# Flamingo-style block: context mixing, quantized feed-forward, cross-attention, and quantized output layer

A Trainium2 kernel in raw Bass, and a series of changes to it. Each change is traced through the code, then its result is given.

The kernel gives each engine its own instruction stream and orders the streams by named semaphores; `Chain.link` makes an engine wait for its own previous instruction. After context mixing, 16 token tiles of four chunks each pass through the feed-forward part, while a delayed query path runs beside it: `q_full` scales the projection in `bank[7]` into `QF`, and `q_bias` brings the biased form `QB` into `QALL`. Attention then runs over four batches of four head groups, with scores and sums in PSUM banks and normalized outputs in `OALL`. A last pipeline takes two tiles per unit through rounding to integers, two projections, a normalization and the final addition into `X`. The arena `B` is laid out again for the later phases, so its buffers reuse bytes of the earlier ones.

## The inputs

The reference program's inputs, by name, type and shape:

~~~text
x: float32 [4, 512, 512]
ctx_2048: float32 [4, 512, 512]
g_xattn: float32 [2]
g_ffn: float32 [2]
L0_xattn_w: float32 [512]
L0_xattn_u: float32 [512]
L0_ffn_w1: float32 [2048, 512]
L0_ffn_w2: float32 [2048, 512]
L0_ffn_w3: float32 [512, 2048]
L1_xattn_wq: float32 [512, 512]
L1_xattn_bq: float32 [512]
L1_xattn_wkv: float32 [1024, 512]
L1_xattn_bkv: float32 [1024]
L1_xattn_wp: float32 [512, 512]
L1_xattn_bp: float32 [512]
L1_ffn_gamma: float32 [512]
L1_ffn_W: float32 [512, 512]
~~~

## The kernel

This version passes the check below. Parts that the changes do not touch are left out, as marked.

~~~python
from contextlib import ExitStack
import concourse.bass as bass
from concourse import mybir
F32 = mybir.dt.float32
F16 = mybir.dt.float16
ALU = mybir.AluOpType
ACT = mybir.ActivationFunctionType
AX = mybir.AxisListType
P = 128
BATCH, SEQ, D = 4, 512, 512
TOK = BATCH * SEQ // P
TB = SEQ // P
DB = D // P
FF = 2048
FB = FF // P
FC = FF // 512
GS = 64
NG = 512 // GS
HEADS, DH = 16, 32
HG = P // DH
SCALE = DH ** -0.5
RND = 12582912.0
XUP = 1024.0
WUP = 256.0
LN_EPS = 1e-5
def up_to(eng, sem, value):
    if isinstance(value, int) and value <= 0:
        return
    eng.wait_ge(sem, value)
class Chain:
    def __init__(self, eng, sem):
        self.eng, self.sem, self.base, self.n = eng, sem, 0, 0
    def link(self, ins):
        ins.then_inc(self.sem, 1)
        self.n += 1
        self.eng.wait_ge(self.sem, self.base + self.n)
    def turn(self, per_turn, k):
        self.before, self.per_turn = self.base + self.n, per_turn
        self.base, self.n = self.before + per_turn * k, 0
    def turns_over(self, turns):
        assert self.n == self.per_turn, (self.n, self.per_turn)
        self.base, self.n = self.before + turns * self.per_turn, 0
def flamingo_kernel(nc, x, ctx_2048, g_xattn, g_ffn, w, u, w1, w2, w3, wq, bq, wkv, bkv, wp, bp, gamma, wl, out):
    stack = ExitStack()
    with stack:
        def sb(name, shape, dt):
            return stack.enter_context(nc.sbuf_tensor(name, shape, dt))
        def sem(name):
            return stack.enter_context(nc.semaphore(name))
# ... lines 50 to 58 left out
        X = sb("X", [P, TOK, D], F32)
        WQT = sb("WQT", [P, DB, D], F16)
        WPT = sb("WPT", [P, DB, D], F16)
        WLT = sb("WLT", [P, DB, D], F16)
# ... lines 63 to 70 left out
        W_, U_, BQ, BK = vec[:, 0:4], vec[:, 4:8], vec[:, 8:12], vec[:, 12:16]
        TG = vec[:, 16:20]
        NWP, UP = vec[:, 20:24], vec[:, 24:28]
        DEC, US, UM = vec[:, 28:32], vec[:, 32:36], vec[:, 36:40]
        ABSM, SWQP, RWQP = vec[:, 40:48], vec[:, 48:56], vec[:, 56:64]
        vrows = sb("vrows", [4 * DB, P], F32)
        ffs = sb("ffs", [P, 16], F32)
        PART, MEAN = ffs[:, 0:4], ffs[:, 4:8]
# ... lines 79 to 89 left out
        A = sb("A", [P, 24576], F16)
# ... lines 91 to 97 left out
        NB = 51200
        B = sb("B", [P, NB], F16)
        used = [0]
        def part(count, dt, pat=None, **kw):
            n16 = count * (2 if dt == F32 else 1)
            a = B[:, used[0]:used[0] + n16]
            used[0] += n16
            assert used[0] <= NB, used[0]
            if dt == F32:
                a = a.bitcast(F32)
            return a.rearrange(pat, **kw) if pat else a
        WKVH = part(DB * 2 * D, F16, "p (k c) -> p k c", k=DB)
        WKVL = part(DB * 2 * D, F16, "p (k c) -> p k c", k=DB)
        CTX = part(TB * D, F32, "p (t d) -> p t d", t=TB)
        XN = part(TB * D, F32, "p (t d) -> p t d", t=TB)
        VT = part(DB * SEQ, F32, "p (k s) -> p k s", k=DB)
        CH = part(DB * SEQ, F16, "p (k s) -> p k s", k=DB)
        CL = part(DB * SEQ, F16, "p (k s) -> p k s", k=DB)
# ... lines 116 to 118 left out
        E = [T32[:, 0, :], T32[:, 1, :]]
        ER, FT, EV, SUMW, SUMV, IOTA, UE0, UEV = (T32[:, n, :] for n in range(2, 10))
        UE = [UE0, part(512, F32)]
        YT = part(512, F32)
        JUNK = part(512, F32)
        KF = part(512, F32)
        KHL = [part(2 * 512, F16, "p (h s) -> p h s", h=2) for _ in range(2)]
        VO = [part(512, F32) for _ in range(2)]
        ints = [XN[:, 0:2, :].rearrange("p t d -> p (t d)").bitcast(F16).rearrange("p (k d) -> p k d", k=DB),
                XN[:, 2:4, :].rearrange("p t d -> p (t d)").bitcast(F16).rearrange("p (k d) -> p k d", k=DB),
                CH]
        wl_raw = VT
        used[0] = 0
        PXN, PT, PD = part(512, F32), part(512, F32), part(512, F32)
        PHL = part(1024, F16, "p (h d) -> p h d", h=2)
        XQT = [part(1024, F16, "p (n t) -> p n t", t=P) for _ in range(2)]
        SAb = [part(512, F32) for _ in range(2)]
        Tb = [part(512, F32) for _ in range(2)]
        Db = [part(512, F32) for _ in range(2)]
        HLb = [part(1024, F16, "p (h d) -> p h d", h=2) for _ in range(FC)]
        HT = [part(1024, F16, "p (n t) -> p n t", t=P) for _ in range(FC)]
        gsm = part(64, F32, "p (n g) -> p n g", g=NG)
        at = used[0]
        KS = A[:, 0:8192].rearrange("p (h s) -> p h s", h=HEADS)
        QS = A[:, 8192:16384].rearrange("p (h s) -> p h s", h=HEADS)
        PR = [A[:, 16384 + 1024 * n:16384 + 1024 * (n + 1)].bitcast(F32) for n in range(8)]
        QALL = part(2 * DB * TOK * P, F16, "p (h k s) -> p h k s", h=2, k=DB)
        LX, LI = part(D, F32), part(D, F16)
        LT = part(D, F16, "p (k t) -> p k t", k=DB)
        SXB, DIAG = part(P, F32), part(P, F32)
        QF, QB = part(D, F32, "p (k t) -> p k t", k=DB), part(D, F32, "p (k t) -> p k t", k=DB)
        QM, QSC, QR = part(4, F32), part(4, F32), part(4, F32)
        VB = part(TB * D, F32, "p (t d) -> p t d", t=TB)
        NMX = part(16, F32, "p (t j) -> p t j", t=TB)
        NHL = part(32, F16, "p (t h j) -> p t h j", t=TB, h=2)
        CT = part(512, F16)
        OT, SM = part(512, F32), part(512, F32)
        RDEN = part(16, F32)
        sc3 = part(64, F32, "p (n t) -> p n t", t=TB)
        FV, FR, ZM, ZAM, ZR, ZSC = (sc3[:, n, 0:2] for n in range(6))
        OM, OSC, OR, OST = (part(TOK, F32) for _ in range(4))
        used[0] = 0
        OALL = part(TOK * D, F32, "p (t d) -> p t d", t=TOK)
        ACC = [part(SEQ, F32) for _ in range(HG)]
        assert used[0] <= at
        used[0] = at
        OI = part(2 * D, F16, "p (t d) -> p t d", t=2)
        OIT = part(2 * D, F16, "p (n t) -> p n t", t=P)
        RO = part(2 * D, F32, "p (t d) -> p t d", t=2)
        Z = part(2 * D, F32, "p (t d) -> p t d", t=2)
        ZI = part(2 * D, F16, "p (t d) -> p t d", t=2)
        ZT = part(2 * D, F16, "p (n t) -> p n t", t=P)
        k_dram = nc.dram_tensor("k_parts", (BATCH, 2, D, SEQ), F16, kind="Internal").ap()
        v_dram = nc.dram_tensor("v_rows", (BATCH, SEQ, D), F32, kind="Internal").ap()
        bank = [stack.enter_context(nc.psum_tensor(f"bank{n}", [P, 512], F32)) for n in range(8)]
# ... lines 174 to 204 left out
        kv_in, q_in = [sem(f"kv_in{g}") for g in range(DB)], [sem(f"q_in{g}") for g in range(DB)]
        ks_ones, row_ps, row_max, c_parts, c_ps, ct_ready, c_in = (
            sem("ks_ones"), sem("row_ps"), sem("row_max"), sem("c_parts"), sem("c_ps"), sem("ct_ready"), sem("c_in"))
        acc_done, sum_ps, x_biased = sem("acc_done"), sem("sum_ps"), sem("x_biased")
        st_ps, exp_done, pv_tile, ot_ready, sm_ready = sem("st_ps"), sem("exp_done"), sem("pv_tile"), sem("ot_ready"), sem("sm_ready")
        o_ps, s_ps, den_ready, o_norm = sem("o_ps"), sem("s_ps"), sem("den_ready"), sem("o_norm")
        osc_ready, o_rounded, oi_ready, oi_ps, oit_out = sem("osc_ready"), sem("o_rounded"), sem("oi_ready"), sem("oi_ps"), sem("oit_out")
        w_ps, ro_ready, ro_scaled, x3_ready, st4, f_ready = sem("w_ps"), sem("ro_ready"), sem("ro_scaled"), sem("x3_ready"), sem("st4"), sem("f_ready")
        zs_ready, z_rounded, zi_ready, zi_ps, zt_out = sem("zs_ready"), sem("z_rounded"), sem("zi_ready"), sem("zi_ps"), sem("zt_out")
        z_ps, z_added = sem("z_ps"), sem("z_added")
        out_done = sem("out_done")
        NSMALL = 9
        T_GROUPS = ([(wkv_hi, WKVH, g) for g in range(4)] + [(wkv_lo, WKVL, g) for g in range(4)]
                    + [(ints[n].rearrange("p k d -> p (k d)"), t, g) for n, t in enumerate((WQT, WPT, WLT)) for g in range(2)])
        bank_rows = lambda g: bank16[g % 4].rearrange("p (t k r) -> p k t r", t=2, k=DB)
        turned_rows = lambda g: T_GROUPS[g][1][:, :, 256 * T_GROUPS[g][2]:256 * T_GROUPS[g][2] + 256].rearrange(
            "p k (t r) -> p k t r", t=2)
        UNITS = TOK // 2
        LAG = 3
        def pipeline(eng, step):
            for s in range(LAG):
                step(s, lambda u: 0 <= u < UNITS)
            with eng.Fori(LAG, UNITS) as s:
                step(s, lambda u: True)
            for s in range(UNITS, UNITS + LAG):
                step(s, lambda u: 0 <= u < UNITS)
        def batches(eng, turn_):
            turn_(0, True, False)
            with eng.Fori(1, BATCH - 1) as b:
                turn_(b, False, False)
            turn_(BATCH - 1, False, True)
        def there(u):
            return not isinstance(u, int) or u >= 0
        def following(b, g):
            return (b, g + 1) if g < DB - 1 else (b + 1, 0)
        def x_turned(eng, k, a):
            eng.wait_ge(xT_in[a], (k + 1) * 16)
        def preceding(b, g):
            return (b, g - 1) if g else (b - 1, DB - 1)
        block = stack.enter_context(nc.Block())
        @block.sync
        def _(sp):
# ... lines 247 to 349 left out
            batches(sp, feed)
            def store(s, live):
                if live(s - LAG):
                    u = s - LAG
                    sp.wait_ge(z_added, u + 1)
                    sp.dma_start(out_rows[:, bass.ds(u * 2, 2), :], X[:, bass.ds(u * 2, 2), :]).then_inc(out_done, 16)
            pipeline(sp, store)
            sp.wait_ge(out_done, 16 * UNITS)
        @block.gpsimd
        def _(pool):
# ... lines 360 to 371 left out
            for b in range(BATCH):
# ... lines 373 to 376 left out
                step.link(nc.gpsimd.tensor_tensor(shift[:, cols], mv[:, cols, 0], rs[:, cols], ALU.mult))
                nc.gpsimd.tensor_scalar(shift[:, cols], shift[:, cols], -1.0, 0.0, ALU.mult, ALU.add).then_inc(rstd_ready, 1)
            pool.wait_ge(vec_act, 2)
            def low_context(b, k):
# ... lines 381 to 383 left out
                if k == 0:
                    up_to(pool, val_ps, DB * b)
                nc.gpsimd.tensor_tensor(CL[:, k, :], VT[:, k, :], CH[:, k, :], ALU.subtract).then_inc(ctx_lo, 1)
            def weights(b, k):
                s = b * DB + k
# ... lines 389 to 397 left out
            def mix(b, first, last):
                for k in range(DB):
# ... lines 400 to 414 left out
                    nc.gpsimd.tensor_tensor(KHL[k % 2][:, 1, :], KF, KHL[k % 2][:, 0, :],
                                            ALU.subtract).then_inc(key_lo, 1)
                    pool.wait_ge(ratio_ready, s + 1)
                    up_to(pool, yT_ps, s)
# ... lines 419 to 426 left out
            def prep(i):
# ... lines 428 to 430 left out
                step.link(nc.gpsimd.tensor_tensor(nm1[:, 0:1], mv1[:, 0, 0:1], rs1[:, 0:1], ALU.mult))
                nc.gpsimd.tensor_tensor(sh1[:, 0:1], held[:, 1:2], nm1[:, 0:1], ALU.subtract).then_inc(rstd2, 1)
            def prep_lo(i):
                pool.wait_ge(xhl, i + 1)
                pool.wait_ge(xhi, i + 1)
                nc.gpsimd.tensor_tensor(PHL[:, 1, :], PD, PHL[:, 0, :], ALU.subtract).then_inc(xlo, 1)
            def lo_part(i, j):
                c = FC * i + j
                pool.wait_ge(d_done, c + 1)
                pool.wait_ge(hi_done, c + 1)
                up_to(pool, hT_in[j], i * 16)
                nc.gpsimd.tensor_tensor(HLb[j][:, 1, :], Db[j % 2], HLb[j][:, 0, :], ALU.subtract).then_inc(lo_done, 1)
            def q_rstd(u):
                pool.wait_ge(st3, u + 1)
                step.link(nc.gpsimd.tensor_tensor(rs1[:, 1:2], mv1[:, 1, 1:2], eps[:, 0:1], ALU.add))
                step.link(nc.gpsimd.tensor_tensor(rs1[:, 1:2], rs1[:, 1:2], half[:, 0:1], ALU.pow))
                step.link(nc.gpsimd.tensor_tensor(nm1[:, 1:2], mv1[:, 1, 0:1], rs1[:, 1:2], ALU.mult))
                nc.gpsimd.tensor_tensor(sh1[:, 1:2], held[:, 1:2], nm1[:, 1:2], ALU.subtract).then_inc(rstd3, 1)
            def q_diag(u):
                pool.wait_ge(qs3, u + 1)
                up_to(pool, sx_ps, u)
                nc.gpsimd.tensor_tensor(DIAG, id32[:, :], QSC[:, 0:1].to_broadcast([P, P]), ALU.mult).then_inc(diag3, 1)
            def q_low(u):
                pool.wait_ge(q_hi, u + 1)
                nc.gpsimd.tensor_tensor(held[:, 0:1], held[:, 1:2], held[:, 1:2], ALU.add)
                cols = bass.ds(u * P, P)
                nc.gpsimd.tensor_tensor(QALL[:, 1, :, cols], QB, QALL[:, 0, :, cols], ALU.subtract).then_inc(q_lo, 1)
            prep(0)
            prep(1)
            prep_lo(0)
            def tiles(k, last):
                for a in range(2):
                    i = 2 * k + a
                    for j in range(FC):
                        if j == 0 and there(i - 3):
                            q_diag(i - 3)
                        if j == 1 and not (last and a == 1):
                            x_turned(pool, k, a)
                            prep_lo(i + 1)
                        if j == 1 and not last:
                            prep(i + 2)
                        if j == 2 and there(i - 2):
                            q_rstd(i - 2)
                        if j == 2 and there(i - 4):
                            q_low(i - 4)
                        lo_part(i, j)
# ... lines 477 to 495 left out
            def add_weights(b, first, last):
                for g in range(DB):
                    n = b * DB + g
                    for t in (1, 2):
                        for j in range(HG):
# ... lines 501 to 505 left out
                            nc.gpsimd.tensor_tensor(ACC[j], PR[j] if t == 1 else ACC[j], PR[(HG * t + j) % 8],
                                                    ALU.add).then_inc(acc_done, 1)
                    rows = X[:, bass.ds(n, 1), :].rearrange("p a d -> p (a d)")
                    nc.gpsimd.tensor_tensor(rows, rows, bp_all[:, :], ALU.add).then_inc(x_biased, 1)
            batches(pool, add_weights)
            pool.wait_ge(x_biased, TOK)
            def out_step(s, live):
                if live(s - 2):
                    pool.wait_ge(st4, s - 1)
                    nc.gpsimd.tensor_tensor(FR, FV, half[:, 0:2], ALU.pow).then_inc(f_ready, 1)
                if live(s - 1):
                    u = s - 1
                    pool.wait_ge(ro_ready, u + 1)
                    on_both = lambda v: v[:, :].rearrange("p (a d) -> p a d", a=1).to_broadcast([P, 2, D])
                    nc.gpsimd.tensor_tensor(RO, RO, on_both(swp_all), ALU.mult).then_inc(ro_scaled, 1)
                    pool.wait_ge(ro_scaled, u + 1)
                    nc.gpsimd.tensor_tensor(held[:, 0:1], held[:, 1:2], held[:, 1:2], ALU.add)
                    rows = X[:, bass.ds(u * 2, 2), :]
                    nc.gpsimd.tensor_tensor(rows, rows, RO, ALU.add).then_inc(x3_ready, 1)
            pipeline(pool, out_step)
        @block.scalar
        def _(act):
            step = Chain(act, act_step)
            act.wait_ge(wkv_in, 16)
            nc.scalar.activation(wkv_hi, wkv_raw, ACT.Copy, scale=WUP).then_inc(wkv_hi_done, 1)
            act.wait_ge(vec_dve, 1)
            nc.scalar.activation(vec[:, 28:40], vec[:, 28:40], ACT.Exp).then_inc(vec_act, 1)
            nc.scalar.activation(TG, TG, ACT.Tanh).then_inc(vec_act, 1)
            act.wait_ge(wl_in, 16)
            nc.scalar.activation(T32[:, 2:6, :], wl_raw, ACT.Abs, accum_out=PART[:, 3:4]).then_inc(wl_sum, 1)
# ... lines 536 to 629 left out
            def prep_hi(i):
                act.wait_ge(xhl, i + 1)
                nc.scalar.copy(PHL[:, 0, :], PD).then_inc(xhi, 1)
# ... lines 633 to 636 left out
            def round_up(c, q):
                act.wait_ge(t_done, c + 1)
                act.wait_ge(silu_done, c + 1)
                nc.scalar.activation(bank[q][:, :], Tb[q], ACT.Copy, bias=RND).then_inc(u_done, 1)
            def high(i, j):
                act.wait_ge(d_done, FC * i + j + 1)
                up_to(act, hT_in[j], i * 16)
                nc.scalar.copy(HLb[j][:, 0, :], Db[j % 2]).then_inc(hi_done, 1)
            def q_norm(u):
                act.wait_ge(rstd3, u + 1)
                up_to(act, li3, u)
                nc.scalar.activation(LX, row(u), ACT.Identity, bias=sh1[:, 1:2], scale=rs1[:, 1:2]).then_inc(lx_done, 1)
            def q_round(u):
                act.wait_ge(qs3, u + 1)
                nc.scalar.activation(LX, LX, ACT.Copy, bias=RND, scale=QR[:, 0:1]).then_inc(rnd3, 1)
            def q_operands(u):
                act.wait_ge(sx_ps, u + 1)
# ... lines 654 to 657 left out
            def q_bias(u):
# ... lines 659 to 664 left out
                act.wait_ge(qb_ready, u + 1)
                nc.scalar.copy(QALL[:, 0, :, bass.ds(u * P, P)], QB).then_inc(q_hi, 1)
            prep_norm(0)
            prep_round(0)
# ... lines 669 to 671 left out
            def tiles(k, last):
                for a in range(2):
                    i = 2 * k + a
                    more = not (last and a == 1)
                    for j in range(FC):
                        c = FC * i + j
                        if j == 0 and there(i - 3):
                            q_round(i - 3)
                        if more and j == 0:
                            prep_round(i + 1)
                        if more and j == 1:
                            x_turned(act, k, a)
                            prep_hi(i + 1)
                        if j == 1 and there(i - 4):
                            q_bias(i - 4)
                        if j == 2 and not last:
                            prep_norm(i + 2)
                        if j == 3 and there(i - 2):
                            q_norm(i - 2)
                        if j == 3 and there(i - 3):
                            q_operands(i - 3)
                        round_up(c, j % 2)
                        if more or j < FC - 1:
                            silu(c + 1, (j + 1) % 2)
                        high(i, j)
# ... lines 697 to 714 left out
            def c_out(b, g):
                n = b * DB + g
                act.wait_ge(c_ps, n + 1)
                up_to(act, c_in, n * 32)
                nc.scalar.copy(CT[0:8, :], bank16[4][0:8, 0:512]).then_inc(ct_ready, 1)
            def ot_out(b, g):
                n = b * DB + g
                act.wait_ge(pv_tile, n * TB + TB)
                up_to(act, o_ps, n)
                nc.scalar.copy(OT, bank[6][:, :]).then_inc(ot_ready, 1)
            def attend(b, first, last):
                for g in range(DB):
                    n = b * DB + g
                    for t in range(TB):
                        if t == 0 and not (first and g == 0):
                            ot_out(*preceding(b, g))
                        up_to(act, pv_tile, n * TB + t - 1)
                        for j in range(HG):
                            if t == TB - 1 and j == 2 and not (last and g == DB - 1):
                                c_out(*following(b, g))
                            if t == 1:
                                up_to(act, sum_ps, n)
                            else:
                                up_to(act, acc_done, n * 8 + (j - 3 if t == 0 else j + 1))
                            act.wait_ge(st_ps, n * 16 + HG * t + j + 1)
                            nc.scalar.activation(PR[(HG * t + j) % 8], bank[2 + j % 2][:, :], ACT.Exp,
                                                 scale=SCALE).then_inc(exp_done, 1)
            c_out(0, 0)
            batches(act, attend)
            ot_out(BATCH - 1, DB - 1)
            def out_step(s, live):
                if live(s):
                    for t in range(2):
                        row = OALL[:, bass.ds(s * 2 + t, 1), :].rearrange("p a d -> p (a d)")
                        last = nc.scalar.activation(row, row, ACT.Copy, bias=RND, scale=OR[:, bass.ds(s * 2 + t, 1)])
                    last.then_inc(o_rounded, 1)
                if live(s - 1):
                    act.wait_ge(w_ps, s)
                    up_to(act, x3_ready, s - 1)
                    for t in range(2):
                        last = nc.scalar.activation(RO[:, t, :], bank[t][:, :], ACT.Copy,
                                                    scale=OST[:, bass.ds((s - 1) * 2 + t, 1)])
                    last.then_inc(ro_ready, 1)
                if live(s - 3):
                    act.wait_ge(zi_ps, s - 2)
                    up_to(act, z_ps, s - 3)
                    nc.scalar.copy(ZT.rearrange("p n t -> p (n t)"), bank16[5]).then_inc(zt_out, 1)
                if live(s):
                    act.wait_ge(oi_ps, s + 1)
                    up_to(act, w_ps, s)
                    nc.scalar.copy(OIT.rearrange("p n t -> p (n t)"), bank16[4]).then_inc(oit_out, 1)
                if live(s - 2):
                    act.wait_ge(zs_ready, s - 1)
                    for t in range(2):
                        last = nc.scalar.activation(Z[:, t, :], Z[:, t, :], ACT.Copy, bias=RND, scale=ZR[:, t:t + 1])
                    last.then_inc(z_rounded, 1)
            act.wait_ge(osc_ready, 1)
            pipeline(act, out_step)
        @block.tensor
        def _(pe):
            mm, turn = nc.tensor.matmul, nc.tensor.transpose
            pe.wait_ge(consts_set, 4)
            pe.wait_ge(small_in, 16 * NSMALL)
            turn(bank[6][:, 0:4 * DB], vrows[:, :], id32[0:4 * DB, 0:4 * DB]).then_inc(vec_ps, 1)
            for g, (src, _, n) in enumerate(T_GROUPS):
                if g == 0:
                    pe.wait_ge(wkv_hi_done, 1)
# ... lines 782 to 909 left out
            def tiles(k, first, last):
                for a in range(2):
                    i = 2 * k + a
                    for j in range(FC):
                        up(i, j, k, a, FC * i + j)
                        if j == 0 and there(i - 4):
                            q_project(i - 4)
                        if j == 2 and there(i - 3):
                            q_turn(i - 3)
                        if not (first and a == 0):
                            down(i - 1, j, 1 - a)
# ... lines 921 to 991 left out
            ORDER = ("r r r v r a s r s r s s",
# ... lines 993 to 995 left out
            def attend(b, first, last):
                for g in range(DB):
                    opening, closing = first and g == 0, last and g == DB - 1
                    n = 0
                    for t in range(TB):
                        j = 0
                        for what in ORDER[t].split():
                            if what == "r":
                                if not closing:
                                    rows(*following(b, g), n)
                                n += 1
                            elif what == "s":
                                scores(b, g, t, j)
                                j += 1
                            elif what == "v" and t:
                                weigh(b, g, t - 1)
                            elif what == "v" and not opening:
                                weigh(*preceding(b, g), TB - 1)
                            elif what in "aod" and not opening:
                                {"a": sum_weights, "o": o_turn, "d": sum_turn}[what](*preceding(b, g))
                            elif what == "c" and not closing:
                                c_turn(*following(b, g))
# ... lines 1018 to 1044 left out
            def out_step(s, live):
                if live(s - 3):
                    u = s - 3
                    pe.wait_ge(zi_ready, u + 1)
                    up_to(pe, zt_out, u)
                    turn_pair(bank16[5], ZI, zi_ps)
                if live(s):
                    pe.wait_ge(oi_ready, s + 1)
                    up_to(pe, oit_out, s)
                    turn_pair(bank16[4], OI, oi_ps)
                if live(s - 3):
                    pe.wait_ge(zt_out, u + 1)
                    up_to(pe, z_added, u)
                    project(2, ZT, WLT, z_ps)
                if live(s):
                    pe.wait_ge(oit_out, s + 1)
                    up_to(pe, ro_ready, s)
                    project(0, OIT, WPT, w_ps)
            pipeline(pe, out_step)
        @block.vector
        def _(dve):
# ... lines 1066 to 1077 left out
            def stats(i):
                nc.vector.bn_stats(st[:, bass.ds(i, 1), :], X[:, bass.ds(i, 1), :])
# ... lines 1080 to 1132 left out
            def residual(b, k):
                dve.wait_ge(yT_ps, b * DB + k + 1)
                rows = X[:, bass.ds(b * TB, TB), k * P:k * P + P]
                stt(rows, bank[3][:, :].rearrange("p (t c) -> p t c", t=TB), TG[:, 0:1], rows,
                    ALU.mult, ALU.add).then_inc(mixed, 1)
            def mix(b, first, last):
                for k in range(DB):
# ... lines 1140 to 1142 left out
                    up_to(dve, uev_ready, s)
                    tt(EV, E[k % 2], VT[:, k, :], ALU.mult).then_inc(ev_ready, 1)
                    nc.vector.tensor_tensor_scan(SUMW, DEC[:, k:k + 1].to_broadcast([P, SEQ]), E[k % 2], 0.0,
                                                 ALU.mult, ALU.add)
                    dve.wait_ge(ev_ready, s + 1)
                    nc.vector.tensor_tensor_scan(SUMV, DEC[:, k:k + 1].to_broadcast([P, SEQ]), EV, 0.0,
                                                 ALU.mult, ALU.add).then_inc(scans_done, 1)
                    dve.wait_ge(scans_done, s + 1)
                    dve.wait_ge(ue_ready, s + 1)
# ... lines 1152 to 1155 left out
                    link(nc.vector.tensor_copy(UEV[:, 0:1], VT[:, k, 0:1]))
                    recip(UE[k % 2], UE[k % 2]).then_inc(ratio_ready, 1)
                    if not (first and k == 0):
                        residual(*preceding(b, k))
# ... lines 1160 to 1162 left out
                    else:
                        dve.wait_ge(v_out[k % 2], (2 * b + k // 2) * 16)
                    stt(VO[k % 2], bank[7][:, :], 1.0 / WUP, bv_all[:, :], ALU.mult, ALU.add).then_inc(val_sb, 1)
            mix(0, True, False)
            with dve.Fori(1, BATCH - 1) as b:
# ... lines 1168 to 1173 left out
            dve.wait_ge(abs_done, DB * BATCH)
            reduce(PART[:, 0:3], absw[:, :, :], AX.X, ALU.add).then_inc(means_in, 1)
            dve.wait_ge(means_ps, 1)
            link(ts(MEAN[:, 0:3], bank[7][:, 0:3], 1.0 / (FF * D), 1e-30, ALU.mult, ALU.max))
# ... lines 1178 to 1192 left out
            link(ts(TMPS, MEAN[:, 0:1], 1.0, None, ALU.mult))
            ts(TMPS, MEAN[:, 0:1], 1.0, None, ALU.mult).then_inc(ff_scales, 1)
            dve.wait_ge(ff_scales, 1)
            grouped = lambda a: a.rearrange("p (g e) -> p g e", g=NG)
            spread = lambda n: gsm[:, n, :].rearrange("p (g e) -> p g e", e=1).to_broadcast([P, NG, GS])
            def prep_stats(i):
                nc.vector.memset(held[:, 3:4], 0.0)
                link(nc.vector.bn_stats(st1[:, 0, :], X[:, bass.ds(i, 1), :].rearrange("p a d -> p (a d)")))
                nc.vector.memset(held[:, 2:3], 0.0)
                nc.vector.bn_aggr(mv1[:, 0, :], st1[:, 0, :]).then_inc(st2, 1)
            def prep_max(i):
                dve.wait_ge(pxn_done, i + 1)
# ... lines 1205 to 1208 left out
            def prep_quant(i):
                tt(grouped(PT), grouped(PXN), spread(6), ALU.mult).then_inc(xt_done, 1)
            def prep_scaled(i):
                dve.wait_ge(xu_done, i + 1)
                up_to(dve, xlo, i)
                stt(grouped(PD), grouped(PT), RND, spread(7), ALU.subtract, ALU.mult).then_inc(xhl, 1)
            def hidden(c, q):
                H = bank[2 + q][:, :]
                dve.wait_ge(b_ps, c + 1)
                dve.wait_ge(silu_done, c + 1)
                up_to(dve, d_done, c)
                stt(H, H, C2, SAb[q], ALU.mult, ALU.mult).then_inc(h_done, 1)
                dve.wait_ge(h_done, c + 1)
                link(reduce(gsm[:, 0, :], grouped(H), AX.X, ALU.max, apply_absolute_value=True))
                link(ts(gsm[:, 1, :], gsm[:, 0, :], 1.0 / 127.0, EPSH, ALU.mult, ALU.max))
                link(recip(gsm[:, 2, :], gsm[:, 1, :]))
                tt(grouped(Tb[q]), grouped(H), spread(2), ALU.mult).then_inc(t_done, 1)
            def scaled(c, q):
                dve.wait_ge(u_done, c + 1)
                up_to(dve, lo_done, c - 1)
                stt(grouped(Db[q]), grouped(bank[q][:, :]), RND, spread(1), ALU.subtract, ALU.mult).then_inc(d_done, 1)
            def residual(i, q):
                if isinstance(i, int):
                    dve.wait_ge(down_ps, FC * (i + 1))
                else:
                    dve.wait_ge(down_ps, (i + 1) * FC)
                rows = X[:, bass.ds(i, 1), :].rearrange("p a d -> p (a d)")
                stt(rows, bank[5 + q][:, :], C3, rows, ALU.mult, ALU.add).then_inc(down_read, 1)
            def q_stats(u):
                dve.wait_ge(down_read, u + 1)
                nc.vector.memset(held[:, 3:4], 0.0)
                link(nc.vector.bn_stats(st1[:, 1, :], X[:, bass.ds(u, 1), :].rearrange("p a d -> p (a d)")))
                nc.vector.memset(held[:, 2:3], 0.0)
                nc.vector.bn_aggr(mv1[:, 1, :], st1[:, 1, :]).then_inc(st3, 1)
            def q_max(u):
                dve.wait_ge(lx_done, u + 1)
                up_to(dve, diag3, u)
                link(reduce(QM[:, 0:1], LX, AX.X, ALU.max, apply_absolute_value=True))
                link(ts(QSC[:, 0:1], QM[:, 0:1], 1.0 / 127.0, 1e-8, ALU.mult, ALU.max))
                recip(QR[:, 0:1], QSC[:, 0:1]).then_inc(qs3, 1)
            def q_ints(u):
                dve.wait_ge(rnd3, u + 1)
                up_to(dve, sx_ps, u)
                ts(LI, LX, RND, 127.0, ALU.subtract, ALU.min).then_inc(li3, 1)
            def q_full(u):
                dve.wait_ge(qp_ps, u + 1)
                up_to(dve, q_hi, u)
                tt(QF, bank[7][:, :].rearrange("p (k t) -> p k t", k=DB),
                   SXB.rearrange("p (a t) -> p a t", a=1).to_broadcast([P, DB, P]), ALU.mult).then_inc(qf_ready, 1)
# ... lines 1258 to 1264 left out
            def tiles(k, first, last):
                for a in range(2):
                    i = 2 * k + a
                    for j in range(FC):
                        c = FC * i + j
                        hidden(c, j % 2)
                        if j == 0 and not (last and a == 1):
                            prep_scaled(i + 1)
                        if j == 1 and not first:
                            residual(i - 2, a)
                        if j == 3 and not last:
                            prep_quant(i + 2)
                        scaled(c, j % 2)
                        if j == 0 and not last:
                            prep_stats(i + 2)
                        if j == 0 and there(i - 3):
                            q_ints(i - 3)
                        if j == 0 and there(i - 4):
                            q_full(i - 4)
                        if j == 1 and there(i - 2):
                            q_stats(i - 2)
                        if j == 2 and not last:
                            prep_max(i + 2)
                        if j == 3 and there(i - 2):
                            q_max(i - 2)
            tiles(0, True, False)
            tiles(1, False, False)
            with dve.Fori(2, TOK // 2 - 1) as k:
                step.turn(38, k - 2)
                tiles(k, False, False)
            step.turns_over(TOK // 2 - 3)
            tiles(TOK // 2 - 1, False, True)
            residual(TOK - 2, 0)
            q_stats(TOK - 2)
            q_ints(TOK - 3)
            q_full(TOK - 4)
            q_max(TOK - 2)
            residual(TOK - 1, 1)
            q_stats(TOK - 1)
            q_full(TOK - 3)
            q_ints(TOK - 2)
            link(ts(LSC, LSC, 1.0 / 127.0, None, ALU.mult))
            ts(LSC, LSC, TG[:, 3:4], None, ALU.mult).then_inc(area_free, 1)
            q_max(TOK - 1)
            q_full(TOK - 2)
            q_ints(TOK - 1)
            q_full(TOK - 1)
            flat = lambda a: a.rearrange("p a d -> p (a d)")
            def maxima(b, g, n):
                r = (b * DB + g) * 16 + n
                j, t = n // TB, n % TB
                dve.wait_ge(row_ps, r + 1)
                reduce(NMX[:, t, j:j + 1], bank[n % 2][:, :], AX.X, ALU.max, negate=True).then_inc(row_max, 1)
            def max_parts(b, g):
                dve.wait_ge(row_max, (b * DB + g) * 16 + 16)
                up_to(dve, c_ps, b * DB + g)
                link(nc.vector.tensor_copy(NHL[:, :, 0, :], NMX))
                tt(NHL[:, :, 1, :], NMX, NHL[:, :, 0, :], ALU.subtract).then_inc(c_parts, 1)
            def sums_out(b, g):
                n = b * DB + g
                dve.wait_ge(sum_ps, n + 1)
                up_to(dve, s_ps, n)
                nc.vector.tensor_copy(SM, bank[7][:, :]).then_inc(sm_ready, 1)
            def invert_sums(b, g):
                n = b * DB + g
                dve.wait_ge(s_ps, n + 1)
                up_to(dve, o_norm, n)
                recip(RDEN, bank[4][:, 0:512:DH]).then_inc(den_ready, 1)
            def normalize(b, g):
                n = b * DB + g
                dve.wait_ge(den_ready, n + 1)
                dve.wait_ge(o_ps, n + 1)
                tt(OALL[:, bass.ds(b * TB, TB), g * P:g * P + P].rearrange("p t (j e) -> p t j e", j=HG),
                   bank[5][:, :].rearrange("p (t j e) -> p t j e", t=TB, j=HG),
                   RDEN.rearrange("p (t j e) -> p t j e", t=TB, e=1).to_broadcast([P, TB, HG, DH]),
                   ALU.mult).then_inc(o_norm, 1)
            def attend(b, first, last):
                for g in range(DB):
                    opening, closing = first and g == 0, last and g == DB - 1
                    for n in range(16):
                        if not closing:
                            maxima(*following(b, g), n)
                        if n == 5 and not opening:
                            sums_out(*preceding(b, g))
                        if n == 12 and not opening:
                            invert_sums(*preceding(b, g))
                    if not closing:
                        max_parts(*following(b, g))
                    if not opening:
                        normalize(*preceding(b, g))
                    if not first:
                        if g == 0:
                            dve.wait_ge(o_norm, b * DB)
                        i = (b - 1) * TB + g
                        reduce(OM[:, bass.ds(i, 1)], OALL[:, bass.ds(i, 1), :], AX.X, ALU.max, apply_absolute_value=True)
            for n in range(16):
                maxima(0, 0, n)
            max_parts(0, 0)
            attend(0, True, False)
            with dve.Fori(1, BATCH - 1) as b:
                step.turn(DB, b - 1)
                attend(b, False, False)
            step.turns_over(BATCH - 2)
            attend(BATCH - 1, False, True)
            sums_out(BATCH - 1, DB - 1)
            invert_sums(BATCH - 1, DB - 1)
            normalize(BATCH - 1, DB - 1)
            dve.wait_ge(o_norm, DB * BATCH)
            link(reduce(OM[:, TOK - TB:TOK], OALL[:, TOK - TB:TOK, :], AX.X, ALU.max, apply_absolute_value=True))
            link(ts(OSC, OM, 1.0 / 127.0, 1e-8, ALU.mult, ALU.max))
            link(recip(OR, OSC))
            ts(OST, OSC, TG[:, 1:2], None, ALU.mult).then_inc(osc_ready, 1)
            pair = lambda a, u: a[:, bass.ds(u * 2, 2), :]
            row = lambda u, t: flat(X[:, bass.ds(u * 2 + t, 1), :])
            def o_ints(u):
                dve.wait_ge(o_rounded, u + 1)
                up_to(dve, oi_ps, u)
                ts(OI, pair(OALL, u), RND, 127.0, ALU.subtract, ALU.min).then_inc(oi_ready, 1)
            def z_stats(u):
                dve.wait_ge(x3_ready, u + 1)
                nc.vector.memset(held[:, 3:4], 0.0)
                for t in range(2):
                    last_ = nc.vector.bn_stats(st1[:, t, :], row(u, t))
                link(last_)
                nc.vector.memset(held[:, 2:3], 0.0)
                for t in range(2):
                    last_ = nc.vector.bn_aggr(mv1[:, t, :], st1[:, t, :])
                link(last_)
                ts(FV, mv1[:, 0:2, 1], 1.0 + 1e-6, 1e-6 * LN_EPS, ALU.mult, ALU.add).then_inc(st4, 1)
            def z_scales(u):
                dve.wait_ge(f_ready, u + 1)
                up_to(dve, zi_ready, u)
                for t in range(2):
                    last_ = stt(Z[:, t, :], row(u, t), mv1[:, t, 0:1], gam_all[:, :], ALU.subtract, ALU.mult)
                link(last_)
                link(reduce(ZM, Z, AX.X, ALU.max, apply_absolute_value=True))
                link(tt(ZAM, ZM, FR, ALU.mult))
                link(ts(ZAM, ZAM, 1e-5, None, ALU.add))
                link(recip(ZR, ZAM))
                stt(ZR, ZR, 127.0, FR, ALU.mult, ALU.mult).then_inc(zs_ready, 1)
            def z_ints(u):
                dve.wait_ge(z_rounded, u + 1)
                up_to(dve, zi_ps, u)
                ts(ZI, Z, RND, 127.0, ALU.subtract, ALU.min).then_inc(zi_ready, 1)
            def z_add(u):
                dve.wait_ge(z_ps, u + 1)
                for t in range(2):
                    last_ = stt(row(u, t), bank[2 + t][:, :], ZSC[:, t:t + 1], row(u, t), ALU.mult, ALU.add)
                last_.then_inc(z_added, 1)
            def out_step(s, live):
                if live(s - 2):
                    z_stats(s - 2)
                if live(s - 3):
                    z_ints(s - 3)
                if live(s):
                    o_ints(s)
                if live(s - 2):
                    z_scales(s - 2)
                if live(s - 3):
                    z_add(s - 3)
                if live(s - 2):
                    up_to(dve, z_added, s - 2)
                    link(ts(ZSC, ZAM, LSC, None, ALU.mult))
            for s in range(LAG):
                out_step(s, lambda u: 0 <= u < UNITS)
            with dve.Fori(LAG, UNITS) as s:
                step.turn(8, s - LAG)
                out_step(s, lambda u: True)
            step.turns_over(UNITS - LAG)
            for s in range(UNITS, UNITS + LAG):
                out_step(s, lambda u: 0 <= u < UNITS)
_INS = ['x', 'ctx_2048', 'g_xattn', 'g_ffn', 'L0_xattn_w', 'L0_xattn_u', 'L0_ffn_w1', 'L0_ffn_w2', 'L0_ffn_w3',
        'L1_xattn_wq', 'L1_xattn_bq', 'L1_xattn_wkv', 'L1_xattn_bkv', 'L1_xattn_wp', 'L1_xattn_bp', 'L1_ffn_gamma',
        'L1_ffn_W']
def kernel(**inputs):
    import numpy as _np
# ... lines 1441 to 1445 left out
    for name in _INS:
        a = _np.ascontiguousarray(inputs[name])
        arrays[f"in_{name}_dram"] = a
        args.append(nc.dram_tensor(f"in_{name}_dram", a.shape, _mybir.dt.from_np(a.dtype), kind="ExternalInput").ap())
    out = nc.dram_tensor("out_0_dram", (BATCH, SEQ, D), F32, kind="ExternalOutput").ap()
# ... lines 1451 to 1454 left out
~~~

## The check

Each version is built for the chip and then run in the instruction-level simulator with its race detector on. The run must end, and the outputs must be finite and agree with the reference within bounds. A version can fail by a data race (a PSUM bank conflict among them), a semaphore race, a deadlock, NaN or inf, wrong values, a read of memory that it has not written, or a refusal by the build. The simulator fills memory that was never written with NaN and refuses most reads of bytes that still belong to an earlier tile.

## Change 1, to the kernel above

~~~diff
--- before.py
+++ after.py
@@ -211,7 +211,7 @@
         osc_ready, o_rounded, oi_ready, oi_ps, oit_out = sem("osc_ready"), sem("o_rounded"), sem("oi_ready"), sem("oi_ps"), sem("oit_out")
         w_ps, ro_ready, ro_scaled, x3_ready, st4, f_ready = sem("w_ps"), sem("ro_ready"), sem("ro_scaled"), sem("x3_ready"), sem("st4"), sem("f_ready")
         zs_ready, z_rounded, zi_ready, zi_ps, zt_out = sem("zs_ready"), sem("z_rounded"), sem("zi_ready"), sem("zi_ps"), sem("zt_out")
-        z_ps, z_added = sem("z_ps"), sem("z_added")
+        z_ps, z_added, centred = sem("z_ps"), sem("z_added"), sem("centred")
         out_done = sem("out_done")
         NSMALL = 9
         T_GROUPS = ([(wkv_hi, WKVH, g) for g in range(4)] + [(wkv_lo, WKVL, g) for g in range(4)]
@@ -742,12 +742,12 @@
             c_out(0, 0)
             batches(act, attend)
             ot_out(BATCH - 1, DB - 1)
+            def o_round(u):
+                for t in range(2):
+                    row = OALL[:, bass.ds(u * 2 + t, 1), :].rearrange("p a d -> p (a d)")
+                    last = nc.scalar.activation(row, row, ACT.Copy, bias=RND, scale=OR[:, bass.ds(u * 2 + t, 1)])
+                last.then_inc(o_rounded, 1)
             def out_step(s, live):
-                if live(s):
-                    for t in range(2):
-                        row = OALL[:, bass.ds(s * 2 + t, 1), :].rearrange("p a d -> p (a d)")
-                        last = nc.scalar.activation(row, row, ACT.Copy, bias=RND, scale=OR[:, bass.ds(s * 2 + t, 1)])
-                    last.then_inc(o_rounded, 1)
                 if live(s - 1):
                     act.wait_ge(w_ps, s)
                     up_to(act, x3_ready, s - 1)
@@ -755,6 +755,13 @@
                         last = nc.scalar.activation(RO[:, t, :], bank[t][:, :], ACT.Copy,
                                                     scale=OST[:, bass.ds((s - 1) * 2 + t, 1)])
                     last.then_inc(ro_ready, 1)
+                if live(s - 2):
+                    act.wait_ge(st4, s - 1)
+                    up_to(act, zs_ready, s - 2)
+                    for t in range(2):
+                        row = X[:, bass.ds((s - 2) * 2 + t, 1), :].rearrange("p a d -> p (a d)")
+                        last = nc.scalar.activation(bank[6 + t][:, :], row, ACT.Identity, bias=mv1[:, t, 0:1], scale=-1.0)
+                    last.then_inc(centred, 1)
                 if live(s - 3):
                     act.wait_ge(zi_ps, s - 2)
                     up_to(act, z_ps, s - 3)
@@ -763,13 +770,17 @@
                     act.wait_ge(oi_ps, s + 1)
                     up_to(act, w_ps, s)
                     nc.scalar.copy(OIT.rearrange("p n t -> p (n t)"), bank16[4]).then_inc(oit_out, 1)
+                if live(s + 1):
+                    o_round(s + 1)
                 if live(s - 2):
                     act.wait_ge(zs_ready, s - 1)
                     for t in range(2):
                         last = nc.scalar.activation(Z[:, t, :], Z[:, t, :], ACT.Copy, bias=RND, scale=ZR[:, t:t + 1])
                     last.then_inc(z_rounded, 1)
             act.wait_ge(osc_ready, 1)
-            pipeline(act, out_step)
+            o_round(0)
+            for s in range(UNITS + LAG):
+                out_step(s, lambda u: 0 <= u < UNITS)
         @block.tensor
         def _(pe):
             mm, turn = nc.tensor.matmul, nc.tensor.transpose
@@ -1366,14 +1377,20 @@
                 attend(b, False, False)
             step.turns_over(BATCH - 2)
             attend(BATCH - 1, False, True)
+            def scales(n, m):
+                link(ts(OSC[:, n:m], OM[:, n:m], 1.0 / 127.0, 1e-8, ALU.mult, ALU.max))
+                link(recip(OR[:, n:m], OSC[:, n:m]))
+                ts(OST[:, n:m], OSC[:, n:m], TG[:, 1:2], None, ALU.mult).then_inc(osc_ready, 1)
+            link(nc.vector.memset(held[:, 2:3], 0.0))
+            scales(0, TOK - TB)
             sums_out(BATCH - 1, DB - 1)
             invert_sums(BATCH - 1, DB - 1)
             normalize(BATCH - 1, DB - 1)
             dve.wait_ge(o_norm, DB * BATCH)
-            link(reduce(OM[:, TOK - TB:TOK], OALL[:, TOK - TB:TOK, :], AX.X, ALU.max, apply_absolute_value=True))
-            link(ts(OSC, OM, 1.0 / 127.0, 1e-8, ALU.mult, ALU.max))
-            link(recip(OR, OSC))
-            ts(OST, OSC, TG[:, 1:2], None, ALU.mult).then_inc(osc_ready, 1)
+            for t in range(TOK - TB, TOK):
+                last_ = reduce(OM[:, t:t + 1], OALL[:, t:t + 1, :], AX.X, ALU.max, apply_absolute_value=True)
+            link(last_)
+            scales(TOK - TB, TOK)
             pair = lambda a, u: a[:, bass.ds(u * 2, 2), :]
             row = lambda u, t: flat(X[:, bass.ds(u * 2 + t, 1), :])
             def o_ints(u):
@@ -1394,14 +1411,16 @@
             def z_scales(u):
                 dve.wait_ge(f_ready, u + 1)
                 up_to(dve, zi_ready, u)
+                dve.wait_ge(centred, u + 1)
                 for t in range(2):
-                    last_ = stt(Z[:, t, :], row(u, t), mv1[:, t, 0:1], gam_all[:, :], ALU.subtract, ALU.mult)
+                    last_ = tt(Z[:, t, :], bank[6 + t][:, :], gam_all[:, :], ALU.mult)
                 link(last_)
                 link(reduce(ZM, Z, AX.X, ALU.max, apply_absolute_value=True))
-                link(tt(ZAM, ZM, FR, ALU.mult))
-                link(ts(ZAM, ZAM, 1e-5, None, ALU.add))
+                for t in range(2):
+                    last_ = ts(ZAM[:, t:t + 1], ZM[:, t:t + 1], FR[:, t:t + 1], 1e-5, ALU.mult, ALU.add)
+                link(last_)
                 link(recip(ZR, ZAM))
-                stt(ZR, ZR, 127.0, FR, ALU.mult, ALU.mult).then_inc(zs_ready, 1)
+                stt(ZR, ZR, -127.0, FR, ALU.mult, ALU.mult).then_inc(zs_ready, 1)
             def z_ints(u):
                 dve.wait_ge(z_rounded, u + 1)
                 up_to(dve, zi_ps, u)
@@ -1428,7 +1447,7 @@
             for s in range(LAG):
                 out_step(s, lambda u: 0 <= u < UNITS)
             with dve.Fori(LAG, UNITS) as s:
-                step.turn(8, s - LAG)
+                step.turn(7, s - LAG)
                 out_step(s, lambda u: True)
             step.turns_over(UNITS - LAG)
             for s in range(UNITS, UNITS + LAG):
~~~

The change moves the subtraction in z_scales to the scalar engine through bank[6 + t] and centred, splits the OSC, OR and OST computation into two osc_ready steps, and issues o_round one unit ahead in an unrolled pipeline. Two things are to be checked: whether the last TB columns of OR and OST are written before ScalarE reads them, and whether bank[6 + t] and mv1 stay unchanged until read.

`scales(0, TOK - TB)` writes columns 0 to 11 of `OR` and `OST`, the second call columns 12 to 15, and ScalarE awaits `osc_ready` only with `act.wait_ge(osc_ready, 1)`. `o_round(0)` reads columns 0 and 1. Each `o_round(s + 1)` follows `act.wait_ge(oi_ps, s + 1)`; the PE raises `oi_ps` after `pe.wait_ge(oi_ready, s + 1)`, and `oi_ready` comes from `o_ints`, queued on VectorE behind both `scales` calls. Columns 12 and 13 of `OR` are first read at s = 5, column 12 of `OST` at s = 7, so both are written before.

For unit u ScalarE writes `bank[6 + t]` after `zs_ready` has reached u, so `z_scales(u - 1)` has read both banks; this loop takes its `project` results from banks 0 to 3 and its transposes from banks 4 and 5. Before unit 0, `bank[6]` was last read by `ot_out`, whose `ot_ready` the PE awaits in `o_turn` before it raises the `o_ps` that `normalize` awaits, and `bank[7]` by `sums_out`; `normalize` and `sums_out` are both queued on VectorE ahead of the `z_stats(0)` whose `st4` ScalarE awaits. `z_scales(u)` waits `centred` for u + 1, and `z_stats(u + 1)`, which rewrites `mv1`, is queued behind it, so ScalarE has read `mv1`.

The `scale=-1.0` and `-127.0` cancel, and 2 + 4 + 1 links match `step.turn(7, s - LAG)`.

Verdict: it passes the check.

Result: the version passed the check.

## Change 2, to the kernel above

~~~diff
--- before.py
+++ after.py
@@ -1272,6 +1272,8 @@
                             prep_scaled(i + 1)
                         if j == 1 and not first:
                             residual(i - 2, a)
+                        if j == 2 and there(i - 4):
+                            q_full(i - 4)
                         if j == 3 and not last:
                             prep_quant(i + 2)
                         scaled(c, j % 2)
@@ -1279,8 +1281,6 @@
                             prep_stats(i + 2)
                         if j == 0 and there(i - 3):
                             q_ints(i - 3)
-                        if j == 0 and there(i - 4):
-                            q_full(i - 4)
                         if j == 1 and there(i - 2):
                             q_stats(i - 2)
                         if j == 2 and not last:
~~~

The change moves the vector engine's q_full(i - 4) from after scaled at j == 0 to before scaled at j == 2 of the same tile. Two things are to be checked: whether q_bias(i - 4), which the scalar engine issues at j == 1, can get its input without holding back the round_up that scaled awaits, and whether bank[7] and SXB still hold unit i - 4 when q_full reads them.

On ScalarE, at j == 1 of tile i, `q_bias(i - 4)` stands before `round_up(c, j % 2)` with c = 4i + 1. `q_bias` copies `QB` into `QALL`, and `QB` is the biased form of `QF`, which `q_full(i - 4)` writes while raising `qf_ready`. On VectorE that call now comes at j == 2, behind `scaled(c, j % 2)` for c = 4i + 1, which waits `u_done` for c + 1.

`there(i - 4)` first holds at i = 4. ScalarE has then issued `round_up` for chunks 0 to 16, so `u_done` is 17, and it stops in `q_bias(0)` with `qf_ready` at 0. VectorE stops in `scaled(17, 1)`, which needs `u_done` at 18. The eighteenth increment belongs to the `round_up` of chunk 17, queued behind `q_bias(0)`; the first `qf_ready` increment belongs to `q_full(0)`, queued behind `scaled(17, 1)`. Both queues are strict FIFO, as the Trainium skill's PSUM page states, so neither call can overtake and the circle is closed.

The second place is never reached: `q_full(0)` does not get to read `bank[7]` and `SXB`. The kernel deadlocks.

Verdict: it deadlocks.

Result: the version deadlocked.

~~~text
DeadlockException: Deadlock detected!
simulate(): machine quiescent with 40 timeline(s) still parked — deadlock:
  core 0 I-1691: parked on SemWait { wait: SyncWait { sync_type: semaphore, id: 179, ant_name: Some("d_done"), wait_mode: sem_ge_reg, wait_value: None, wait_reg: Some("Pool_tmp_1687") }, receive_overhead_ns: 8 }
  core 0 I-3273: parked on SemWait { wait: SyncWait { sync_type: semaphore, id: 202, ant_name: Some("qf_ready"), wait_mode: sem_ge_reg, wait_value: None, wait_reg: Some("Activation_tmp_3269") }, receive_overhead_ns: 4 }
  core 0 I-368: parked on SemWait { wait: SyncWait { sync_type: semaphore, id: 180, ant_name: Some("hi_done"), wait_mode: sem_ge_imm, wait_value: Some(18), wait_reg: None }, receive_overhead_ns: 0 }
[cut]
~~~

## Change 3, on top of change 1

~~~diff
--- before.py
+++ after.py
@@ -1381,7 +1381,6 @@
                 link(ts(OSC[:, n:m], OM[:, n:m], 1.0 / 127.0, 1e-8, ALU.mult, ALU.max))
                 link(recip(OR[:, n:m], OSC[:, n:m]))
                 ts(OST[:, n:m], OSC[:, n:m], TG[:, 1:2], None, ALU.mult).then_inc(osc_ready, 1)
-            link(nc.vector.memset(held[:, 2:3], 0.0))
             scales(0, TOK - TB)
             sums_out(BATCH - 1, DB - 1)
             invert_sums(BATCH - 1, DB - 1)
~~~

The change deletes the linked memset of held[:, 2:3] that stood between the last attend and scales(0, TOK - TB) on the vector engine. Two things are to be checked: whether the Chain counts stay consistent with one link fewer, and whether the OM columns written by the last reduce in attend have landed before the first ts in scales reads them.

`link` adds one to `self.n` and waits for `self.base + self.n`; `turn` later starts from that same sum. The deleted link stood after `step.turns_over(BATCH - 2)` and outside the last loop, where the links per trip stay 2 + 4 + 1 = 7 against `step.turn(7, s - LAG)`. The counts stay consistent.

In `attend(BATCH - 1, False, True)` at g = 3, VectorE issues `normalize(3, 2)` and then the reduce into `OM[:, bass.ds(i, 1)]` with i = 2 * 4 + 3 = 11. That reduce carries no increment. The next instruction is the first `ts` of `scales(0, TOK - TB)`, which reads `OM[:, 0:12]`, column 11 included. The last wait VectorE made is in `normalize`, for `den_ready` and `o_ps`; `den_ready` covers the `recip` of `invert_sums`, which precedes the reduce.

The Trainium skill's VectorE page says that the pipeline drain is no data-visibility fence: it does not make a read after a write on the same engine safe, and consecutive instructions were measured reading stale data. The `ts` directly follows the reduce with nothing awaited between, so column 11 is read in a data race.

Verdict: it fails with a data race.

Result: the version failed with a data race.

~~~text
RaceCondition: Single-core race (core 0)
READ(B) without proper synchronization with prior op WRITE(B) which is DVE instruction #1294, but this READ is only synchronized with DVE instructions through #1292.
Prior Instruction I-10725 : DVE TensorReduce out=[dt.float32@B_set+24263:[[25600, 128], [1, 1]]] in=[dt.float32@B_set+5632:[[25600, 128], [512, 1], [1, 512]]] op=AluOpType.max axis=AxisListType.X apply_absolute_value=True 
Current Instruction I-10726 : DVE TensorScalarPtr out=[dt.float32@B_set+24268:[[25600, 128], [1, 12]]] in=[dt.float32@B_set+24252:[[25600, 128], [1, 12]], 0.007874015748031496, 0.00000001] op0=AluOpType.mult reverse0=False op1=AluOpType.max reverse1=False apply_transpose=False is_tensor_scalar_addr=False is_scalar_tensor_tensor=False is_tensor_tensor_scan=False negate_second_output=False  update:S[dve_step]++1
~~~

## Change 4, to the kernel above

~~~diff
--- before.py
+++ after.py
@@ -1235,7 +1235,6 @@
                 rows = X[:, bass.ds(i, 1), :].rearrange("p a d -> p (a d)")
                 stt(rows, bank[5 + q][:, :], C3, rows, ALU.mult, ALU.add).then_inc(down_read, 1)
             def q_stats(u):
-                dve.wait_ge(down_read, u + 1)
                 nc.vector.memset(held[:, 3:4], 0.0)
                 link(nc.vector.bn_stats(st1[:, 1, :], X[:, bass.ds(u, 1), :].rearrange("p a d -> p (a d)")))
                 nc.vector.memset(held[:, 2:3], 0.0)
@@ -1272,6 +1271,8 @@
                             prep_scaled(i + 1)
                         if j == 1 and not first:
                             residual(i - 2, a)
+                        if j == 2 and there(i - 4):
+                            q_full(i - 4)
                         if j == 3 and not last:
                             prep_quant(i + 2)
                         scaled(c, j % 2)
@@ -1279,8 +1280,6 @@
                             prep_stats(i + 2)
                         if j == 0 and there(i - 3):
                             q_ints(i - 3)
-                        if j == 0 and there(i - 4):
-                            q_full(i - 4)
                         if j == 1 and there(i - 2):
                             q_stats(i - 2)
                         if j == 2 and not last:
@@ -1295,11 +1294,13 @@
             step.turns_over(TOK // 2 - 3)
             tiles(TOK // 2 - 1, False, True)
             residual(TOK - 2, 0)
+            dve.wait_ge(down_read, TOK - 1)
             q_stats(TOK - 2)
             q_ints(TOK - 3)
             q_full(TOK - 4)
             q_max(TOK - 2)
             residual(TOK - 1, 1)
+            dve.wait_ge(down_read, TOK)
             q_stats(TOK - 1)
             q_full(TOK - 3)
             q_ints(TOK - 2)
~~~

The change takes the down_read wait out of q_stats, puts such waits before the two q_stats calls after the loop, and moves q_full(i - 4) to j == 2 before scaled. Two things are to be checked: whether the X row written by residual is complete when bn_stats in tiles reads it, and whether q_bias at j == 1 can proceed with q_full issued at j == 2.

In tile 2, inside `tiles(1, False, False)`, VectorE issues at j == 1 `residual(0, 0)`, which writes row 0 of `X` and raises `down_read`, then `scaled(9, 1)`, then `q_stats(0)`: a memset and `bn_stats` on that row. `scaled` waits `u_done` for 10 and `lo_done` for 8. `round_up` of chunk 9 waited `t_done` for 10, raised by the last `tt` of `hidden(9, 1)`, ahead of the residual; `lo_done` goes back to `scaled(7, 1)`, earlier still. No wait covers the residual's write, so `bn_stats` races with it on `X`. The added waits guard rows 14 and 15 only.

The Trainium skill's VectorE page reports that one intervening Vector instruction removes such a stale read. Two stand here, so by that measurement a chip would read the finished row; the check's rule is broken.

The second place holds a fault too. In tile 4 `q_bias(0)` precedes the `round_up` of chunk 17 on ScalarE, while `q_full(0)` stands behind `scaled(17, 1)`, which awaits that `round_up`: a circle. Tile 2 comes before tile 4, so the race is met first.

Verdict: it fails with a data race.

Result: the version failed with a data race.

~~~text
RaceCondition: Single-core race (core 0)
READ(X) without proper synchronization with prior op WRITE(X) which is DVE instruction #347, but this READ is only synchronized with DVE instructions through #346.
Prior Instruction I-9177 : DVE TensorScalarPtr wait:S[down_ps]>=4 out=[dt.float32@X_set:[[8192, 128], [1, 512]]] in=[dt.float32@bank5_set:[[512, 128], [1, 512]], dt.float32@ffs_set+11:[[16, 128], [1, 1]], dt.float32@X_set:[[8192, 128], [1, 512]]] op0=AluOpType.mult reverse0=False op1=AluOpType.add reverse1=False apply_transpose=False is_tensor_scalar_addr=False is_scalar_tensor_tensor=True is_tensor_tensor_scan=False negate_second_output=False  update:S[down_read]++1
Current Instruction I-9182 : DVE BNStats out=[dt.float32@st1_set+6:[[24, 128], [1, 6]]] in=[dt.float32@X_set:[[8192, 128], [1, 512]]]  update:S[dve_step]++1
~~~

## Change 5, on top of change 1

~~~diff
--- before.py
+++ after.py
@@ -743,6 +743,8 @@
             batches(act, attend)
             ot_out(BATCH - 1, DB - 1)
             def o_round(u):
+                if u == UNITS - TB // 2:
+                    act.wait_ge(osc_ready, 2)
                 for t in range(2):
                     row = OALL[:, bass.ds(u * 2 + t, 1), :].rearrange("p a d -> p (a d)")
                     last = nc.scalar.activation(row, row, ACT.Copy, bias=RND, scale=OR[:, bass.ds(u * 2 + t, 1)])
~~~

The change makes o_round wait for osc_ready to reach 2 when u equals UNITS - TB // 2. Two things are to be checked: whether that unit is the first to read an OR column from the second scales call, with u a Python integer at every call, and whether the vector engine reaches its second osc_ready increment without needing scalar work placed behind this wait.

`UNITS` is 8 and `TB` is 4, so the test names u = 6. `o_round(u)` reads `OR` columns 2u and 2u + 1: units 0 to 5 read columns 0 to 11, written by `scales(0, TOK - TB)`, and unit 6 is the first to read from columns 12 to 15. The calls are `o_round(0)` and `o_round(s + 1)` under `for s in range(UNITS + LAG)`, a Python loop in which `live(s + 1)` admits 1 to 7. The argument is an integer each time, and the test is true once.

`scales` is called twice with one `osc_ready` increment each, so 2 is the full count. Before the second call VectorE needs the last head group; ScalarE's part of it, `ot_out(BATCH - 1, DB - 1)`, precedes even `act.wait_ge(osc_ready, 1)`. The new wait is reached at s = 5, behind `act.wait_ge(oi_ps, s + 1)` for 6. Those six counts need `o_ints(0)` to `o_ints(5)`, which VectorE queues behind the second `scales`, so `osc_ready` is already at 2 once they have arrived. The wait therefore depends on no scalar work behind it.

Verdict: it passes the check.

Result: the version passed the check.
